# A change to a kernel

A Trainium2 kernel in Tile for eight cores. Each change is traced through the code before it is run; then its result is given, and at the end why.

## The inputs

From the reference program:

~~~python
kernel_name = 'mk_cond_seq_d2_seqx_r4_830f2a'
~~~

The reference program's inputs, by name, type and shape, before any split over the cores:

~~~text
x: bfloat16 [8, 512, 256]
cond_256: bfloat16 [8, 64]
L0_cond_attn_gamma_w: bfloat16 [256, 64]
L0_cond_attn_beta_w: bfloat16 [256, 64]
L0_cond_W_q: bfloat16 [256, 256]
L0_cond_W_k: bfloat16 [256, 256]
L0_cond_W_v: bfloat16 [256, 256]
L0_cond_W_o: bfloat16 [256, 256]
L0_cond_attn_alpha_w: bfloat16 [256, 64]
L0_cond_ffn_gamma_w: bfloat16 [256, 64]
L0_cond_ffn_beta_w: bfloat16 [256, 64]
L0_cond_gate_w: bfloat16 [1024, 256]
L0_cond_hidden_w: bfloat16 [1024, 256]
L0_cond_out_w: bfloat16 [256, 1024]
L0_cond_out_b: bfloat16 [256]
L0_cond_ffn_alpha_w: bfloat16 [256, 64]
L1_cond_norm_w: bfloat16 [256, 64]
L1_cond_up_w: bfloat16 [2048, 256]
L1_cond_down_w: bfloat16 [256, 1024]
~~~

## The kernel

This version passes the check below.

~~~python
from contextlib import ExitStack
import numpy as np
import concourse.bass as bass
import concourse.tile as tile
from concourse import mybir
from concourse.kernels.custom_comms.operand import get_peer_info
from concourse.libnrt import PhysicalAddress, logical_to_physical_core_id
from concourse.masks import make_identity
BF = mybir.dt.bfloat16
F16 = mybir.dt.float16
F32 = mybir.dt.float32
I32 = mybir.dt.int32
ALU = mybir.AluOpType
ACT = mybir.ActivationFunctionType
AX = mybir.AxisListType
ET = mybir.EngineType
P = 128
D = 256
H = 16
FF = 1024
EPS = 1e-6
MAGIC = float(0x5F3759DF)
def input_shard_spec():
    b = ("core_a", "core_b", "hbm")
    return {
        "x": (b, None, None), "cond_256": (b, None),
        "L0_cond_gate_w": (b, None), "L0_cond_hidden_w": (b, None), "L1_cond_up_w": (b, None),
        "L0_cond_out_w": (None, b), "L1_cond_down_w": (None, b),
    }
def kernel(tc, ins, outs):
    nc = tc.nc
    out = outs[0]
    PSUM = bass.MemoryType.PSUM
    mask_np = np.zeros((P, 2), np.float32)
    mask_np[:, 0] = ((np.arange(P) // 16) % 2 == 0)
    mask_np[:, 1] = ((np.arange(P) // 16) % 2 == 1)
    mask_d = nc.inline_tensor(mask_np)
    with (
        tc.sbuf_pool(name="cst", bufs=1) as cst,
        tc.sbuf_pool(name="wk", bufs=2) as wk,
        ExitStack() as es,
        ExitStack() as ms,
    ):
        ms.enter_context(tc.manual_schedule(engines={ET.PE, ET.Activation, ET.DVE, ET.SP, ET.Pool}))
        ybuf = cst.tile([P, 8, 4, D], BF, name="ybuf")
        gh = cst.tile([P, 8, 2, 2, P], BF, name="gh")
        od = cst.tile([P, 8, 2, D], BF, name="od")
        uT = cst.tile([P, 8, 2, D], BF, name="uT")
        cc = es.enter_context(tc.collective(replica_groups=[list(range(8))],
                                            shared_outs=[ybuf[:], gh[:], od[:], uT[:]], sems=7))
        ident = cst.tile([P, P], BF, name="ident")
        make_identity(nc, ident[:])
        warm = cst.tile([P, 4], F32, name="warm")
        nc.gpsimd.memset(warm[:], -0.5)
        def load(eng, n, shape, pat, **kw):
            t = cst.tile(shape, BF, name="n_" + n)
            eng.dma_start(t[:], ins[n].rearrange(pat, **kw))
            return t
        x_sb = cst.tile([P, 4, D], BF, name="x_sb")
        nc.sync.dma_start(x_sb[:], ins["x"][0].rearrange("(p q) d -> p q d", p=P))
        cond_names = [
            "L0_cond_attn_gamma_w", "L0_cond_attn_beta_w", "L0_cond_attn_alpha_w",
            "L0_cond_ffn_gamma_w", "L0_cond_ffn_beta_w", "L0_cond_ffn_alpha_w", "L1_cond_norm_w",
        ]
        cw = cst.tile([P, 7, 2, 64], BF, name="cw")
        tb = cst.tile([P, 64], BF, name="tb")
        mask = cst.tile([P, 2], F32, name="mask")
        wn = {}
        for i in range(2):
            nc.scalar.dma_start(cw[:, i], ins[cond_names[i]].rearrange("(c p) t -> p c t", p=P))
        nc.sync.dma_start(tb[:], ins["cond_256"][0:1, :].broadcast_to([P, 64]))
        for n in ("W_k", "W_q", "W_v"):
            wn[n] = load(nc.sync, "L0_cond_" + n, [P, 2, D], "(c p) i -> p c i", p=P)
        nc.gpsimd.dma_start(mask[:], mask_d[:, :])
        gs = load(nc.gpsimd, "L0_cond_gate_w", [P, D], "p i -> p i")
        hs = load(nc.gpsimd, "L0_cond_hidden_w", [P, D], "p i -> p i")
        os_ = load(nc.sync, "L0_cond_out_w", [P, 2, P], "(c p) i -> p c i", p=P)
        ds_ = load(nc.sync, "L1_cond_down_w", [P, 2, P], "(c p) i -> p c i", p=P)
        us = load(nc.sync, "L1_cond_up_w", [P, 2, D], "(c p) i -> p c i", p=P)
        for i in range(2, 7):
            nc.sync.dma_start(cw[:, i], ins[cond_names[i]].rearrange("(c p) t -> p c t", p=P))
        won = load(nc.sync, "L0_cond_W_o", [P, 2, D], "(c p) i -> p c i", p=P)
        outb = load(nc.sync, "L0_cond_out_b", [1, D], "(o d) -> o d", o=1)
        exps = cst.tile([P, 1], F32, name="exps")
        nc.scalar.activation(exps[:], warm[:, 0:1], ACT.Exp)
        ones_f = cst.tile([P, P], F32, name="ones_f")
        nc.vector.memset(ones_f[:], 1.0)
        ones_b = cst.tile([P, P], BF, name="ones_b")
        nc.vector.memset(ones_b[:], 1.0)
        vaug = cst.tile([P, 4, H, 17], BF, name="vaug")
        nc.vector.memset(vaug[:, :, :, 16:17], 1.0)
        wkM = cst.tile([P, 2, 2, D], BF, name="wkM")
        nc.vector.memset(wkM[:], 0.0)
        def rsqrt(dst, ss, n):
            v = wk.tile([P, n], F32, name=f"rs_v{n}")
            nc.gpsimd.tensor_scalar(v[:], ss, 1.0 / D, EPS, ALU.mult, ALU.add)
            nc.gpsimd.tensor_tensor(dst, v[:], warm[:, 0:n], ALU.pow)
        def sumsq_a(acc, src):
            j = wk.tile([P, D], BF, name="sqa")
            nc.scalar.activation(j[:], src, ACT.Square, accum_out=acc)
        def sumsq_v(acc, src):
            j = wk.tile([P, D], BF, name="sqj")
            nc.vector.scalar_tensor_tensor(j[:], src, 1.0, src, ALU.mult, ALU.mult, accum_out=acc)
        ss = cst.tile([P, 4], F32, name="ss1")
        for q in range(2):
            sumsq_v(ss[:, q : q + 1], x_sb[:, q])
        for q in range(2, 4):
            sumsq_a(ss[:, q : q + 1], x_sb[:, q])
        r1 = cst.tile([P, 4], F32, name="r1")
        rsqrt(r1[:], ss[:], 4)
        xn = cst.tile([P, 4, D], BF, name="xn")
        cv = cst.tile([P, 7, 2], F32, name="cv")
        def cond_vec(lo, hi, eng):
            n = 2 * (hi - lo)
            cprod = cst.tile([P, n, 64], F32, name=f"cprod{lo}")
            eng.tensor_tensor(
                cprod[:], cw[:, lo:hi].rearrange("p a c t -> p (a c) t"),
                tb[:].unsqueeze(1).broadcast_to([P, n, 64]), ALU.mult)
            return cprod
        def cond_red(cprod, lo, hi):
            nc.vector.tensor_reduce(cv[:, lo:hi].rearrange("p a c -> p (a c)"), cprod[:], AX.X, ALU.add)
        cond_red(cond_vec(0, 2, nc.vector), 0, 2)
        for q in range(4):
            nc.vector.tensor_scalar(xn[:, q], x_sb[:, q], r1[:, q : q + 1], None, ALU.mult)
        o_nat = cst.tile([P, 4, D], BF, name="o_nat")
        oT = cst.tile([P, 2, 512], BF, name="oT")
        hT = cst.tile([P, 2, 512], BF, name="hT")
        h2T = cst.tile([P, 2, 512], BF, name="h2T")
        h3T = cst.tile([P, 2, 512], BF, name="h3T")
        qT = cst.tile([P, 2, 512], BF, name="qT")
        kM = cst.tile([P, 2, 2, 512], BF, name="kM")
        x2 = cst.tile([P, 4, D], F32, name="x2")
        x3 = cst.tile([P, 4, D], F32, name="x3")
        yo = cst.tile([P, 4, D], BF, name="yo")
        aT = cst.tile([P, 8, 512], BF, name="aT")
        wT = {n: cst.tile([P, 2, D], BF, name="t" + n) for n in ("W_q", "W_k", "W_v")}
        woT = cst.tile([P, 2, D], BF, name="woT")
        wo_s = cst.tile([P, 2, D], BF, name="wo_s")
        dq = cst.tile([P, 8, D], F16, name="dq")
        dT = cst.tile([P, 8, D], BF, name="dT")
        owT = cst.tile([P, 8, D], BF, name="owT")
        arow = cst.tile([P, D], BF, name="arow")
        wm = cst.tile([P, 2], F32, name="wm")
        brow = cst.tile([1, D], BF, name="brow")
        def evac_v(dst, ps):
            nc.vector.tensor_copy(dst, ps)
        def evac_a(dst, ps):
            nc.scalar.copy(dst, ps)
        ident16 = cst.tile([P, P], F16, name="ident16")
        nc.gpsimd.tensor_copy(ident16[:], ident[:])
        def tr_blocks(pool, dst, srcs, evac, idn=None, dt=BF):
            ps = pool.tile([P, 8, P], dt, name="g")
            for i, s in enumerate(srcs):
                nc.tensor.transpose(ps[:, i], s, ident[:] if idn is None else idn)
            evac(dst, ps[:, 0 : len(srcs)])
        def w256(pool, src, dst, evac):
            tr_blocks(pool, dst[:].rearrange("p k (c o) -> p (k c) o", c=2),
                      [src[:, c, k * P : (k + 1) * P] for k in range(2) for c in range(2)], evac)
        def oT_half(pool, half):
            ps = pool.tile([P, 2, 2, P], BF, name="g")
            for c in range(2):
                for q in range(2):
                    nc.tensor.transpose(ps[:, c, q], o_nat[:, 2 * half + q, c * P : (c + 1) * P], ident[:])
            nc.vector.tensor_copy(oT[:, :, half * 256 : half * 256 + 256], ps[:].rearrange("p c q t -> p c (q t)"))
        def wo_half(pool, half):
            ps = pool.tile([P, 2, D], F32, name="g")
            for q in range(2):
                t = (2 * half + q) * P
                for k in range(2):
                    nc.tensor.matmul(ps[:, q], oT[:, k, t : t + P], woT[:, k], start=k == 0, stop=k == 1)
            nc.vector.tensor_tensor(x2[:, 2 * half : 2 * half + 2], ps[:], x_sb[:, 2 * half : 2 * half + 2], ALU.add)
        def norm_a(xin, half, act):
            s1 = wk.tile([P, 2], F32, name="s1")
            r = wk.tile([P, 2], F32, name="r")
            xnq = wk.tile([P, 2, D], BF, name="xnq")
            for q in range(2):
                (sumsq_a if act else sumsq_v)(s1[:, q : q + 1], xin[:, 2 * half + q])
            rsqrt(r[:], s1[:], 2)
            return xnq, r
        def norm_x(hold, xin, half):
            xnq, r = hold
            nc.gpsimd.tensor_scalar(xnq[:, 1], xin[:, 2 * half + 1], r[:, 1:2], 1.0, ALU.mult, ALU.mult)
            nc.vector.tensor_scalar(xnq[:, 0], xin[:, 2 * half], r[:, 0:1], None, ALU.mult)
        def norm_b(pool, hold, dst, half, gi, bi):
            xnq = hold[0]
            ps = pool.tile([P, 2, 2, P], BF, name="g")
            for c in range(2):
                for q in range(2):
                    nc.tensor.transpose(ps[:, c, q], xnq[:, q, c * P : (c + 1) * P], ident[:])
            for c in range(2):
                o_ = dst[:, c, half * 256 : half * 256 + 256]
                i_ = ps[:, c].rearrange("p q t -> p (q t)")
                if bi is not None:
                    nc.vector.tensor_scalar(o_, i_, cv[:, gi, c : c + 1], cv[:, bi, c : c + 1], ALU.mult, ALU.add)
                else:
                    nc.vector.tensor_scalar(o_, i_, cv[:, gi, c : c + 1], None, ALU.mult)
        def ffn1_f(pool, half, f):
            t = slice(half * 256, half * 256 + 256)
            ps = pool.tile([P, 2, 256], F32, name="g")
            for i in range(2):
                for k in range(2):
                    nc.tensor.matmul(ps[:, i], gh[:, f, i, k], h2T[:, k, t], start=k == 0, stop=k == 1)
            th = wk.tile([P, 256], F32, name="th")
            u = wk.tile([P, 256], BF, name="u")
            nc.scalar.activation(th[:], ps[:, 0], ACT.Tanh, scale=0.5)
            nc.vector.scalar_tensor_tensor(u[:], th[:], 1.0, ps[:, 0], ALU.add, ALU.mult)
            nc.vector.tensor_tensor(aT[:, f, t], u[:], ps[:, 1], ALU.mult)
        def ffn1_out(pool, q):
            ps = pool.tile([P, D], F32, name="g")
            t = q * P
            nc.tensor.matmul(ps[:], ones_b[0:1, :], brow[:], start=True, stop=False)
            for f in range(8):
                nc.tensor.matmul(ps[:], aT[:, f, t : t + P], owT[:, f], start=False, stop=f == 7)
            nc.vector.tensor_tensor(x3[:, q], ps[:], x2[:, q], ALU.add)
        with (
            tc.tile_pool(name="psS", bufs=2, space=PSUM) as psS,
            tc.tile_pool(name="psO", bufs=2, space=PSUM) as psO,
            tc.tile_pool(name="psG", bufs=2, space=PSUM) as psG,
            tc.sbuf_pool(name="pT", bufs=8) as ppT,
        ):
            def heat(n):
                dummy = psO.tile([P, P], F32, name="o")
                for _ in range(n):
                    nc.tensor.matmul(dummy[:], ident[:], ident[:], start=True, stop=True)
            heat(24)
            pw = psS.tile([P, 2, 4, 2, P], BF, name="s")
            for i, w in enumerate((wn["W_k"], wn["W_q"])):
                for k in range(2):
                    for c in range(2):
                        nc.tensor.transpose(pw[:, i, 2 * k + c, 0], w[:, c, k * P : (k + 1) * P], ident[:])
            for e in range(2):
                nc.scalar.copy(wkM[:, e].rearrange("p k (c g e d) -> p (k c) g e d", c=2, g=4, e=2)[:, :, :, e],
                               pw[:, 0, :, 0].rearrange("p a (g e d) -> p a g e d", g=4, e=2)[:, :, :, e])
            pv = psS.tile([P, 2, 4, 2, P], BF, name="s")
            for k in range(2):
                for c in range(2):
                    nc.tensor.transpose(pv[:, 0, 2 * k + c, 0], wn["W_v"][:, c, k * P : (k + 1) * P], ident[:])
            nc.vector.tensor_copy(wT["W_v"][:].rearrange("p k (c o) -> p (k c) o", c=2), pv[:, 0, :, 0])
            nc.scalar.copy(wT["W_q"][:].rearrange("p k (c o) -> p (k c) o", c=2), pw[:, 1, :, 0])
            gh_m = cst.tile([P, 4, P], BF, name="gh_m")
            od_m = cst.tile([P, 4, P], BF, name="od_m")
            up_m = cst.tile([P, 4, P], BF, name="up_m")
            def send(i, dst, src):
                inc = cc.remote_dma_broadcast_einops(dst, src, remote_sem=cc.sems[4 + i], repeat="R p f -> S p R f")
                cc.wait_inc(cc.sems[4 + i], inc, acquire=[dst])
            tr_blocks(psG, gh_m[:], [w[:, k * P : (k + 1) * P] for w in (gs, hs) for k in range(2)], evac_a)
            send(0, gh[:].rearrange("p r i k o -> p r (i k o)"), gh_m[:].rearrange("p a o -> p (a o)"))
            tr_blocks(psG, od_m[:], [w[:, c] for w in (os_, ds_) for c in range(2)], evac_a)
            send(1, od[:].rearrange("p r i o -> p r (i o)"), od_m[:].rearrange("p a o -> p (a o)"))
            ph = [psS.tile([P, 4, P], BF, name="s"), psO.tile([P, 4, P], BF, name="o")]
            for c in range(2):
                for q in range(4):
                    nc.tensor.transpose(ph[c][:, q], xn[:, q, c * P : (c + 1) * P], ident[:])
            hT4 = hT[:].rearrange("p c (q t) -> p c q t", q=4)
            nc.scalar.activation(hT4[:, 0], ph[0][:], ACT.Identity, bias=cv[:, 1, 0:1], scale=cv[:, 0, 0:1])
            nc.vector.tensor_scalar(hT4[:, 1], ph[1][:], cv[:, 0, 1:2], cv[:, 1, 1:2], ALU.mult, ALU.add)
            heat(13)
            def q_proj(pool, name, c, hf, evac):
                t = slice(hf * 256, hf * 256 + 256)
                ps = pool.tile([P, 256], F32, name=name)
                for k in range(2):
                    nc.tensor.matmul(ps[:], wT["W_q"][:, k, c * P : (c + 1) * P], hT[:, k, t], start=k == 0, stop=k == 1)
                evac(qT[:, c, t], ps[:])
            def k_proj(pool, name, c, e, t0, n, evac):
                t = slice(t0, t0 + n)
                ps = pool.tile([P, n], F32, name=name)
                for k in range(2):
                    nc.tensor.matmul(ps[:], wkM[:, e, k, c * P : (c + 1) * P], hT[:, k, t], start=k == 0, stop=k == 1)
                evac(kM[:, e, c, t], ps[:])
            def v_proj(g):
                ps = psG.tile([P, 2, D], F32, name="g")
                for i in range(2):
                    for k in range(2):
                        nc.tensor.matmul(ps[:, i], hT[:, k, (2 * g + i) * P : (2 * g + i + 1) * P], wT["W_v"][:, k],
                                         start=k == 0, stop=k == 1)
                nc.vector.tensor_copy(vaug[:, 2 * g : 2 * g + 2, :, 0:16], ps[:].rearrange("p a (h d) -> p a h d", h=H))
            k_proj(psG, "g", 0, 0, 0, 256, evac_v)
            k_proj(psG, "g", 0, 1, 0, 256, evac_a)
            q_proj(psO, "o", 0, 0, evac_v)
            def S_step(half, c, j0, kc):
                s = psS.tile([P, 2, 2, 256], F32, name="s")
                for e in range(2):
                    for i in range(2):
                        r = 32 * (j0 + i)
                        nc.tensor.matmul(s[:, i, e], kM[r : r + 32, e, c, kc * P : (kc + 1) * P],
                                         qT[r : r + 32, c, half * 256 : half * 256 + 256], start=True, stop=True)
                pt = ppT.tile([P, 2, 2, 256], BF, name="pt")
                nc.scalar.activation(pt[:], s[:], ACT.Exp, scale=0.25)
                return pt
            cur_o = [None]
            def AV_step(half, c, j0, kc, pt):
                if kc == 0:
                    cur_o[0] = psO.tile([P, 2, 4, 17], F32, name="o")
                o = cur_o[0]
                for i in range(2):
                    for e in range(2):
                        h = 8 * c + 2 * (j0 + i) + e
                        for q in range(2):
                            nc.tensor.matmul(o[:, q, 2 * i + e], pt[:, i, e, q * P : (q + 1) * P], vaug[:, kc, h],
                                             start=kc == 0 and i + e + q == 0, stop=kc == 3 and i + e + q == 3)
                if kc == 3:
                    h0 = 8 * c + 2 * j0
                    rec = wk.tile([P, 2, 4, 1], F32, name="rec")
                    nc.vector.reciprocal(rec[:], o[:, :, :, 16:17])
                    dst = o_nat[:, 2 * half : 2 * half + 2, h0 * 16 : h0 * 16 + 64].rearrange("p q (h d) -> p q h d", h=4)
                    nc.vector.tensor_tensor(dst, o[:, :, :, 0:16], rec[:].broadcast_to([P, 2, 4, 16]), ALU.mult)
            def down_a():
                wsum = cst.tile([P, 1], F32, name="wsum")
                nc.vector.tensor_reduce(wsum[:], od[:, :, 1], AX.XY, ALU.add, apply_absolute_value=True)
                hold["wsum"] = wsum
            def down_b():
                ps = psG.tile([P, 1], F32, name="g")
                nc.tensor.matmul(ps[:], ones_f[:], hold["wsum"][:], start=True, stop=True)
                nc.vector.tensor_scalar(wm[:, 0:1], ps[:], 1.0 / (D * FF), 1e-5, ALU.mult, ALU.max)
                nc.vector.reciprocal(wm[:, 1:2], wm[:, 0:1])
            def down_c():
                nc.vector.tensor_scalar(dq[:], od[:, :, 1], wm[:, 1:2], 1536.0, ALU.mult, ALU.add)
                nc.vector.tensor_scalar(dq[:], dq[:], 1537.0, 1535.0, ALU.min, ALU.max)
                nc.vector.tensor_scalar(dT[:], dq[:], -1536.0, None, ALU.add)
            def cond_a():
                hold["cp"] = cond_vec(2, 7, nc.gpsimd)
            def cond_b():
                cond_red(hold["cp"], 2, 7)
                nc.vector.tensor_scalar(cv[:, 6], cv[:, 6], 1.0, None, ALU.add)
                for c in range(2):
                    nc.gpsimd.tensor_scalar(wo_s[:, c], won[:, c], cv[:, 2, c : c + 1], 1.0, ALU.mult, ALU.mult)
                dg = cst.tile([P, 2, P], BF, name="dg")
                for c in range(2):
                    nc.vector.tensor_scalar(dg[:, c], ident[:], cv[:, 5, c : c + 1], None, ALU.mult)
                hold["dg"] = dg
            def alpha_row():
                ps = psG.tile([P, D], F32, name="g")
                for c in range(2):
                    nc.tensor.matmul(ps[:, c * P : (c + 1) * P], ones_b[:], hold["dg"][:, c], start=True, stop=True)
                nc.vector.tensor_scalar(arow[:], ps[:], 0.5, None, ALU.mult)
                nc.vector.scalar_tensor_tensor(brow[:], arow[0:1, :], 2.0, outb[:], ALU.mult, ALU.mult)
                nc.gpsimd.tensor_tensor(owT[:], od[:, :, 0], arow[:].unsqueeze(1).broadcast_to([P, 8, D]), ALU.mult)
            def up_send():
                tr_blocks(psG, up_m[:], [us[:, a, k * P : (k + 1) * P] for k in range(2) for a in range(2)], evac_v)
                send(2, uT[:].rearrange("p r k o -> p r (k o)"), up_m[:].rearrange("p a o -> p (a o)"))
            hold = {}
            def f_norm_a(key, xin, half):
                hold[key] = norm_a(xin, half, False)
            def heat_g(n):
                dummy = psO.tile([P, P], F32, name="o")
                for _ in range(n):
                    nc.tensor.matmul(dummy[:], ident[:], ident[:], start=True, stop=True)
            hA = lambda: heat_g(7)
            h = lambda n: lambda: heat_g(n)
            fill = {
                0: [lambda: k_proj(psG, "g", 0, 0, 256, 256, evac_v), lambda: k_proj(psG, "g", 0, 1, 256, 256, evac_v), h(4)],
                1: [lambda: v_proj(0), lambda: v_proj(1), cond_a],
                2: [lambda: k_proj(psG, "g", 1, 0, 0, 512, evac_v), lambda: k_proj(psG, "g", 1, 1, 0, 512, evac_v)],
                3: [lambda: q_proj(psG, "g", 1, 0, evac_v), up_send, h(4)],
                4: [cond_b, h(9)],
                5: [lambda: q_proj(psG, "g", 0, 1, evac_v), lambda: q_proj(psG, "g", 1, 1, evac_v), h(4)],
                6: [alpha_row, lambda: w256(psG, wo_s, woT, evac_v), h(5)],
                7: [down_a, h(9)],
                8: [h(9)],
                9: [lambda: wo_half(psG, 0), lambda: f_norm_a("n2", x2, 0), lambda: norm_x(hold["n2"], x2, 0), h(4)],
                10: [down_b, h(9)],
                11: [lambda: norm_b(psG, hold["n2"], h2T, 0, 3, 4), h(6), down_c],
                12: [lambda: ffn1_f(psG, 0, 0), lambda: ffn1_f(psG, 0, 1)],
                13: [lambda: ffn1_f(psG, 0, 2), lambda: ffn1_f(psG, 0, 3)],
                14: [lambda: ffn1_f(psG, 0, 4), lambda: ffn1_f(psG, 0, 5)],
                15: [lambda: ffn1_f(psG, 0, 6), lambda: ffn1_f(psG, 0, 7)],
            }
            steps = [(half, c, j0, kc) for half in range(2) for c in range(2) for j0 in (0, 2) for kc in range(4)]
            pend = []
            def flush(n):
                while len(pend) > n:
                    st, pt = pend.pop(0)
                    AV_step(*st, pt)
            for pi in range(16):
                cur = [(st, S_step(*st)) for st in steps[2 * pi : 2 * pi + 2]]
                if pi == 9:
                    oT_half(psG, 0)
                if pi > 2:
                    flush(0)
                for fn in fill[pi]:
                    fn()
                if pi == 2:
                    flush(0)
                pend += cur
            st = {}
            def f2_gate(q):
                gl = wk.tile([P, 2, 512], BF, name="gl")
                psg = psS.tile([P, 2, 512], F32, name="s")
                for n in range(2):
                    for k in range(2):
                        nc.tensor.matmul(psg[:, n], h3T[:, k, q * P : (q + 1) * P],
                                         uT[:, 4 + 2 * n : 6 + 2 * n, k], start=k == 0, stop=k == 1)
                nc.scalar.activation(gl[:], psg[:], ACT.Gelu)
                st[q] = gl
            def f2_val(q, via_act=False):
                gl = st[q]
                hq = wk.tile([P, 2, 512], BF, name="hq")
                psv = psS.tile([P, 2, 512], F32, name="s")
                for n in range(2):
                    for k in range(2):
                        nc.tensor.matmul(psv[:, n], h3T[:, k, q * P : (q + 1) * P],
                                         uT[:, 2 * n : 2 * n + 2, k], start=k == 0, stop=k == 1)
                if via_act:
                    vb = wk.tile([P, 2, 512], BF, name="vb")
                    nc.scalar.copy(vb[:], psv[:])
                    psv = vb
                st[q] = (gl, psv, hq)
            def f2_mul(q):
                gl, psv, hq = st[q]
                nc.vector.tensor_tensor(hq[:], psv[:], gl[:], ALU.mult)
            def f2_max(q):
                hq = st[q][2]
                am = wk.tile([P, 1], F32, name="am")
                nc.vector.tensor_reduce(am[:], hq[:].rearrange("p a b -> p (a b)"), AX.X, ALU.max, apply_absolute_value=True)
                st[q] = (hq, am)
            def f2_q(q):
                hq, am = st[q]
                sc = wk.tile([P, 2], F32, name="sc")
                nc.vector.tensor_scalar(sc[:, 1:2], am[:], 1e-5, 1.0 / 127.0, ALU.max, ALU.mult)
                nc.vector.reciprocal(sc[:, 0:1], sc[:, 1:2])
                qi = wk.tile([P, 8, P], F16, name="qi")
                nc.vector.tensor_scalar(qi[:].rearrange("p a b -> p (a b)"), hq[:].rearrange("p a b -> p (a b)"),
                                        sc[:, 0:1], 1536.0, ALU.mult, ALU.add)
                dsc = wk.tile([P, 1], F32, name="dsc")
                nc.vector.tensor_tensor(dsc[:], sc[:, 1:2], wm[:, 0:1], ALU.mult)
                st[q] = (qi, dsc)
            def f2_tr(q):
                qi, dsc = st[q]
                pst = psG.tile([P, 8, P], F16, name="g")
                for f in range(8):
                    nc.tensor.transpose(pst[:, f], qi[:, f], ident16[:])
                qT2 = wk.tile([P, 8, P], BF, name="qT2")
                nc.scalar.activation(qT2[:], pst[:], ACT.Copy, bias=-1536.0)
                st[q] = (qT2, dsc)
            def f2_down(q):
                qT2, dsc = st[q]
                psy = psO.tile([P, D], F32, name="o")
                for f in range(8):
                    nc.tensor.matmul(psy[:], qT2[:, f], dT[:, f], start=f == 0, stop=f == 7)
                nc.vector.scalar_tensor_tensor(yo[:, q], psy[:], dsc[:], x3[:, q], ALU.mult, ALU.add)
            def sums(xin, q, act):
                s1 = wk.tile([P, 1], F32, name="s1q", bufs=4)
                (sumsq_a if act else sumsq_v)(s1[:], xin[:, q])
                return s1
            def rs(s1):
                r = wk.tile([P, 1], F32, name="rq", bufs=4)
                rsqrt(r[:], s1[:], 1)
                return r
            def xnorm(xin, q, r, eng):
                t = wk.tile([P, D], BF, name="xq", bufs=4)
                if eng is nc.scalar:
                    nc.scalar.mul(t[:], xin[:, q], r[:])
                else:
                    eng.tensor_scalar(t[:], xin[:, q], r[:], 1.0, ALU.mult, ALU.mult)
                return t
            def norm_T(t, dst, q, gi, bi, act):
                ps = psG.tile([P, 2, P], BF, name="g")
                for c in range(2):
                    nc.tensor.transpose(ps[:, c], t[:, c * P : (c + 1) * P], ident[:])
                for c in range(2):
                    d_ = dst[:, c, q * P : (q + 1) * P]
                    g_, b_ = cv[:, gi, c : c + 1], cv[:, bi, c : c + 1] if bi is not None else 0.0
                    if act:
                        nc.scalar.activation(d_, ps[:, c], ACT.Identity, bias=b_, scale=g_)
                    elif bi is None:
                        nc.vector.tensor_scalar(d_, ps[:, c], g_, None, ALU.mult)
                    else:
                        nc.vector.tensor_scalar(d_, ps[:, c], g_, b_, ALU.mult, ALU.add)
            def ffn1_b(f):
                t = slice(256, 512)
                ps = (psG if f % 2 else psO).tile([P, 2, 256], F32, name="g" if f % 2 else "o")
                for i in range(2):
                    for k in range(2):
                        nc.tensor.matmul(ps[:, i], gh[:, f, i, k], h2T[:, k, t], start=k == 0, stop=k == 1)
                th = wk.tile([P, 256], F32, name="th")
                u = wk.tile([P, 256], BF, name="u")
                hb = wk.tile([P, 256], BF, name="hb")
                nc.scalar.activation(th[:], ps[:, 0], ACT.Tanh, scale=0.5)
                nc.scalar.copy(hb[:], ps[:, 1])
                nc.vector.scalar_tensor_tensor(u[:], th[:], 1.0, ps[:, 0], ALU.add, ALU.mult)
                nc.gpsimd.tensor_tensor(aT[:, f, t], u[:], hb[:], ALU.mult)
            def heat_s(n):
                dummy = psS.tile([P, 512], F32, name="s")
                for _ in range(n):
                    nc.tensor.matmul(dummy[:], ident[:], hT[:, 0], start=True, stop=True)
            ffn1_out(psG, 0)
            s0 = sums(x3, 0, False)
            ffn1_out(psG, 1)
            s1 = sums(x3, 1, False)
            r0, r1_ = rs(s0), rs(s1)
            flush(0)
            nc.scalar.activation(exps[:], warm[:, 0:1], ACT.Gelu)
            t0 = xnorm(x3, 0, r0, nc.vector)
            t1 = xnorm(x3, 1, r1_, nc.gpsimd)
            oT_half(psG, 1)
            norm_T(t0, h3T, 0, 6, None, True)
            wo_half(psG, 1)
            f2_gate(0)
            norm_T(t1, h3T, 1, 6, None, True)
            s2, s3 = sums(x2, 2, True), sums(x2, 3, True)
            r2, r3 = rs(s2), rs(s3)
            f2_val(0)
            t2 = xnorm(x2, 2, r2, nc.vector)
            t3 = xnorm(x2, 3, r3, nc.vector)
            f2_mul(0)
            f2_gate(1)
            norm_T(t2, h2T, 2, 3, 4, True)
            norm_T(t3, h2T, 3, 3, 4, False)
            ffn1_b(0)
            ffn1_b(1)
            f2_val(1, True)
            ffn1_b(2)
            f2_max(0)
            ffn1_b(3)
            f2_q(0)
            ffn1_b(4)
            f2_tr(0)
            ffn1_b(5)
            f2_mul(1)
            ffn1_b(6)
            ffn1_b(7)
            f2_down(0)
            ffn1_out(psG, 2)
            s2 = sums(x3, 2, True)
            ffn1_out(psG, 3)
            s3 = sums(x3, 3, True)
            r2, r3 = rs(s2), rs(s3)
            f2_max(1)
            t2 = xnorm(x3, 2, r2, nc.vector)
            t3 = xnorm(x3, 3, r3, nc.vector)
            heat_s(4)
            norm_T(t2, h3T, 2, 6, None, True)
            f2_gate(2)
            norm_T(t3, h3T, 3, 6, None, False)
            f2_q(1)
            f2_val(2)
            f2_tr(1)
            f2_gate(3)
            f2_mul(2)
            f2_val(3, True)
            f2_down(1)
            f2_max(2)
            f2_q(2)
            f2_mul(3)
            heat_s(2)
            f2_tr(2)
            f2_max(3)
            f2_q(3)
            f2_down(2)
            heat_s(2)
            f2_tr(3)
            f2_down(3)
            ms.close()
        for arm in tc.SwitchCoreId([ET.Pool, ET.SP], n=256):
            r = arm.logical % 8
            base = arm.logical - r
            addr = [PhysicalAddress.from_phys(logical_to_physical_core_id(base + k, arm.node_id_4), node_id=arm.node_id_4)
                    for k in range(8)]
            if r == 0:
                total = sum(bin(get_peer_info(addr[k], addr[0]).peer_dma_mask).count("1") for k in range(1, 8))
                cc.wait_entry_barrier(synchronizes=[ybuf[:]])
                for q in range(4):
                    nc.sync.dma_start(out[0].rearrange("(p q) d -> p q d", p=P)[:, q], yo[:, q])
                    cc.wait_inc(cc.sems[q], total, acquire=[ybuf[:, :, q]])
                    nc.sync.dma_start(out[1:8].rearrange("b (p q) d -> p b q d", p=P)[:, :, q], ybuf[:, 1:8, q])
            else:
                peer = get_peer_info(addr[r], addr[0])
                for q in range(4):
                    cc.remote_dma(ybuf[:, r, q], yo[:, q], remote_sem=cc.sems[q], pid=peer.peer_pid, routing_id=peer.peer_routing_id,
                                  dma_engine_mask=peer.peer_dma_mask)
~~~

## The check

Each version is built for the chip and then run in the instruction-level simulator with its race detector on. The run must end, and the outputs must be finite and agree with the reference within bounds. A version can fail by a data race, a semaphore race, a deadlock, NaN or inf, wrong values, a read of memory that it has not written, or a refusal by the build. The simulator fills memory that was never written with NaN and refuses most reads of bytes that still belong to an earlier tile. Tile gives a tile its slot at its first write; tiles of one tag take their slots in the order in which the code first writes them, while other ready work may be reordered; a deadlock over slots is found when the kernel is built.

## Change 1, to the kernel above

~~~diff
--- before.py
+++ after.py
@@ -19,7 +19,7 @@
 H = 16
 FF = 1024
 EPS = 1e-6
-MAGIC = float(0x5F3759DF)
+SAFE = 60.0
 def input_shard_spec():
     b = ("core_a", "core_b", "hbm")
     return {
@@ -31,10 +31,7 @@
     nc = tc.nc
     out = outs[0]
     PSUM = bass.MemoryType.PSUM
-    mask_np = np.zeros((P, 2), np.float32)
-    mask_np[:, 0] = ((np.arange(P) // 16) % 2 == 0)
-    mask_np[:, 1] = ((np.arange(P) // 16) % 2 == 1)
-    mask_d = nc.inline_tensor(mask_np)
+    hm_d = nc.inline_tensor((np.arange(P)[:, None] // 16 == np.arange(8)[None, :]).astype(np.float32))
     with (
         tc.sbuf_pool(name="cst", bufs=1) as cst,
         tc.sbuf_pool(name="wk", bufs=2) as wk,
@@ -64,14 +61,14 @@
         ]
         cw = cst.tile([P, 7, 2, 64], BF, name="cw")
         tb = cst.tile([P, 64], BF, name="tb")
-        mask = cst.tile([P, 2], F32, name="mask")
+        hm = cst.tile([P, 8], F32, name="hm")
         wn = {}
         for i in range(2):
             nc.scalar.dma_start(cw[:, i], ins[cond_names[i]].rearrange("(c p) t -> p c t", p=P))
         nc.sync.dma_start(tb[:], ins["cond_256"][0:1, :].broadcast_to([P, 64]))
         for n in ("W_k", "W_q", "W_v"):
             wn[n] = load(nc.sync, "L0_cond_" + n, [P, 2, D], "(c p) i -> p c i", p=P)
-        nc.gpsimd.dma_start(mask[:], mask_d[:, :])
+        nc.gpsimd.dma_start(hm[:], hm_d[:, :])
         gs = load(nc.gpsimd, "L0_cond_gate_w", [P, D], "p i -> p i")
         hs = load(nc.gpsimd, "L0_cond_hidden_w", [P, D], "p i -> p i")
         os_ = load(nc.sync, "L0_cond_out_w", [P, 2, P], "(c p) i -> p c i", p=P)
@@ -338,6 +335,32 @@
             def up_send():
                 tr_blocks(psG, up_m[:], [us[:, a, k * P : (k + 1) * P] for k in range(2) for a in range(2)], evac_v)
                 send(2, uT[:].rearrange("p r k o -> p r (k o)"), up_m[:].rearrange("p a o -> p (a o)"))
+            fb = cst.tile([P, 2, 2, 512], BF, name="fb")
+            mx = cst.tile([P, 2, 2], F32, name="mx")
+            def pmax(o_, a, b):
+                nc.gpsimd.tensor_tensor(o_, a, b, ALU.abs_max)
+            def bound_k():
+                pmax(fb[:, 1, 0], kM[:, 0, 0], kM[:, 1, 0])
+                pmax(fb[:, 1, 1], kM[:, 0, 1], kM[:, 1, 1])
+            def bound_q():
+                pmax(fb[:, 0, :, 0:256], qT[:, :, 0:256], qT[:, :, 256:512])
+                pmax(fb[:, 1, :, 0:256], fb[:, 1, :, 0:256], fb[:, 1, :, 256:512])
+            def bound_f():
+                for n in (128, 64):
+                    pmax(fb[:, :, :, 0:n], fb[:, :, :, 0:n], fb[:, :, :, n : 2 * n])
+            def bound_a():
+                nc.vector.tensor_reduce(mx[:], fb[:, :, :, 0:64], AX.X, ALU.max, apply_absolute_value=True)
+                prod = cst.tile([P, 2], F32, name="prod")
+                nc.vector.tensor_tensor(prod[:], mx[:, 0], mx[:, 1], ALU.mult)
+                hold["prod"] = prod
+            def bound_b():
+                ps = psG.tile([1, 2, 8], F32, name="g")
+                for c in range(2):
+                    nc.tensor.matmul(ps[:, c], hold["prod"][:, c : c + 1], hm[:], start=True, stop=True)
+                bm = cst.tile([1, 1], F32, name="bm")
+                nc.vector.tensor_reduce(bm[:], ps[:], AX.XY, ALU.max)
+                nc.vector.tensor_scalar(flag[:], bm[:], SAFE / 0.25, None, ALU.is_gt)
+            flag = cst.tile([1, 1], I32, name="flag")
             hold = {}
             def f_norm_a(key, xin, half):
                 hold[key] = norm_a(xin, half, False)
@@ -356,12 +379,12 @@
                 5: [lambda: q_proj(psG, "g", 0, 1, evac_v), lambda: q_proj(psG, "g", 1, 1, evac_v), h(4)],
                 6: [alpha_row, lambda: w256(psG, wo_s, woT, evac_v), h(5)],
                 7: [down_a, h(9)],
-                8: [h(9)],
+                8: [bound_k, h(9)],
                 9: [lambda: wo_half(psG, 0), lambda: f_norm_a("n2", x2, 0), lambda: norm_x(hold["n2"], x2, 0), h(4)],
-                10: [down_b, h(9)],
+                10: [down_b, bound_q, bound_f, h(9)],
                 11: [lambda: norm_b(psG, hold["n2"], h2T, 0, 3, 4), h(6), down_c],
-                12: [lambda: ffn1_f(psG, 0, 0), lambda: ffn1_f(psG, 0, 1)],
-                13: [lambda: ffn1_f(psG, 0, 2), lambda: ffn1_f(psG, 0, 3)],
+                12: [bound_a, lambda: ffn1_f(psG, 0, 0), lambda: ffn1_f(psG, 0, 1)],
+                13: [bound_b, lambda: ffn1_f(psG, 0, 2), lambda: ffn1_f(psG, 0, 3)],
                 14: [lambda: ffn1_f(psG, 0, 4), lambda: ffn1_f(psG, 0, 5)],
                 15: [lambda: ffn1_f(psG, 0, 6), lambda: ffn1_f(psG, 0, 7)],
             }
@@ -551,6 +574,49 @@
             f2_tr(3)
             f2_down(3)
             ms.close()
+            redo = nc.values_load(flag[0:1, 0:1], engines=(ET.PE, ET.Activation, ET.DVE, ET.Pool),
+                                  skip_runtime_bounds_check_because="a comparison wrote 0 or 1")
+            with tc.If(redo != 0):
+                for q in range(4):
+                    for hd in range(H):
+                        c, e, r0 = hd // 8, hd % 2, 32 * ((hd % 8) // 2)
+                        s = psS.tile([P, 512], F32, name="s")
+                        nc.tensor.matmul(s[:], qT[r0 : r0 + 32, c, q * P : (q + 1) * P], kM[r0 : r0 + 32, e, c, :],
+                                         start=True, stop=True)
+                        mx = wk.tile([P, 2], F32, name="rmx")
+                        nc.vector.tensor_reduce(mx[:, 0:1], s[:], AX.X, ALU.max)
+                        nc.vector.tensor_scalar(mx[:, 1:2], mx[:, 0:1], -0.25, None, ALU.mult)
+                        pe_ = wk.tile([P, 512], BF, name="pe_")
+                        nc.scalar.activation(pe_[:], s[:], ACT.Exp, bias=mx[:, 1:2], scale=0.25)
+                        pst = psG.tile([P, 4, P], BF, name="g")
+                        for kc in range(4):
+                            nc.tensor.transpose(pst[:, kc], pe_[:, kc * P : (kc + 1) * P], ident[:])
+                        pq = wk.tile([P, 4, P], BF, name="pq")
+                        nc.vector.tensor_copy(pq[:], pst[:])
+                        o = psO.tile([P, 17], F32, name="o")
+                        for kc in range(4):
+                            nc.tensor.matmul(o[:], pq[:, kc], vaug[:, kc, hd], start=kc == 0, stop=kc == 3)
+                        rec = wk.tile([P, 1], F32, name="rrec")
+                        nc.vector.reciprocal(rec[:], o[:, 16:17])
+                        nc.vector.tensor_scalar(o_nat[:, q, hd * 16 : hd * 16 + 16], o[:, 0:16], rec[:], None, ALU.mult)
+                for half in range(2):
+                    oT_half(psG, half)
+                    wo_half(psG, half)
+                    hn = norm_a(x2, half, False)
+                    norm_x(hn, x2, half)
+                    norm_b(psG, hn, h2T, half, 3, 4)
+                    for f in range(8):
+                        ffn1_f(psG, half, f)
+                    for q in (2 * half, 2 * half + 1):
+                        ffn1_out(psG, q)
+                        norm_T(xnorm(x3, q, rs(sums(x3, q, False)), nc.vector), h3T, q, 6, None, False)
+                        f2_gate(q)
+                        f2_val(q)
+                        f2_mul(q)
+                        f2_max(q)
+                        f2_q(q)
+                        f2_tr(q)
+                        f2_down(q)
         for arm in tc.SwitchCoreId([ET.Pool, ET.SP], n=256):
             r = arm.logical % 8
             base = arm.logical - r
~~~

### Trace

1. Hunks in order.
 - `MAGIC` goes and `SAFE = 60.0` comes.
 - The inline `mask_np` [128,2] becomes `hm_d` [128,8]; tile `mask` becomes `hm`, with the same Pool DMA.
 - New functions `pmax`, `bound_k/q/f/a/b` use tiles `fb` [P,2,2,512] BF, `mx`, `prod`, `bm`, `flag` [1,1] I32 and one psG "g" tile [1,2,8] F32.
 - `fill` entries 8, 10, 12 and 13 gain calls.
 - After `ms.close()` come `nc.values_load(flag...)` and `tc.If(redo != 0)`, which redo attention and everything after it, with new wk tags `rmx`, `pe_`, `pq`, `rrec`, and tags "s", "g", "o" in PSUM.

2. Removed names. Is `MAGIC` or `mask` still read? `rsqrt` uses `ALU.pow` with `warm`, not MAGIC. `mask[` appears only in the removed DMA; `dma_engine_mask` and `peer_dma_mask` are other names. No reader is left behind.

3. `hm`. The value is 1 where p // 16 equals the column: 8 groups of 16 partitions, one per head of a 128-row half `c`. The DMA fills all 128x8 F32 elements and the only reader is the matmul in `bound_b`; Tile orders that pair.

4. Definition order. `bound_b` names `flag` and `bound_a` names `hold`, both assigned below the functions. The functions run only from the `fill` loop, later still. The loop inside the If rebinds `mx`, which `bound_a` closes over, but `bound_a` ran at `pi == 12`. `r0`, `s`, `o`, `c`, `e` are rebound too; the helpers called later take parameters or use their own loop names. Closed.

5. `bound_k` at pi=8 reads `kM[:, 0, 0]`, `kM[:, 1, 0]`, `kM[:, 0, 1]`, `kM[:, 1, 1]`, each [P,512]. Writers: c=0 columns 0..255 before the loop, 256..511 in fill 0, c=1 in fill 2. All precede pi=8 in program order. Since one of e=0 and e=1 is zero on each row, the abs maximum is |k|. Output `fb[:, 1, c]` covers all 512 columns.

6. `bound_q` at pi=10. `qT` is written for (c=0,h=0) before the loop, (1,0) in fill 3, and (0,1),(1,1) in fill 5. Complete. `fb[:, 0, :, 0:256]` is written; `fb[:, 0, :, 256:512]` never is. Does anything read that NaN half? The second `pmax` reads only index 1 there. `bound_f` with n=128 reads columns 0..255, with n=64 reads 0..127, and `bound_a` reads 0..63. All were written.

7. Legality on Pool. Operands are SBUF BF only, so the Trainium skill's ban on GpSimd in PSUM is respected. Each in-place output coincides with its first input, and the second input is a disjoint column range. Every core touches its own partitions, so one Pool instruction reading another core's partitions does not arise. The [P,2,2,n] view has at most three free dimensions, and the first two merge (strides 1024 and 512). Is `ALU.abs_max` accepted for a Pool tensor_tensor? The Trainium skill does not say; nothing printed refuses it, so it stays a small residual risk.

8. `bound_a`: a DVE reduce of [P,2,2,64] over X into [P,2,2] F32, with the same max and absolute flags as `f2_max`. `prod` = mx[:,0]*mx[:,1], [P,2]: q side times k side per c. Partitions line up, because row p of half c is the same head element in q and k.

9. `bound_b`: lhsT `prod[:, c:c+1]` is [128,1], rhs `hm` is [128,8], output [1,8]; both F32, as in `down_b`. The second `start=True` clears bits in the same bank, yet neither column group accumulates afterwards, so the data of c=0 remains. The reduce over XY reads exactly the 16 written values. The compare against 240 gives 0 or 1, converted into I32. `flag` is written unconditionally.

10. Manual schedule cycle? PE at fill 13 needs DVE `prod` (fill 12), which needs Pool `bound_f` (fill 10), which needs Pool `bound_k` (fill 8). Pool in between does `rsqrt` and `norm_x` for n2, needing DVE work of fill 9. Each edge points back in program order. The new "g" tile is released by its DVE reduce before the next two "g" tiles are needed. No cycle.

11. PSUM and SBUF space. Tag sizes keep their maxima: "s" 4 KiB x 2 = 4 banks, "o" 2, "g" 2, total 8. The new uses are [P,512] F32 at 2 KiB, [P,4,P] BF at 1 KiB, [P,17] F32 and the [1,2,8] F32 tile of `bound_b`. SBUF grows by about 8.2 KiB (fb 4 KiB, `pe_` and `pq` 2 KiB each). Large tiles: shared 40 KiB, `aT` 8 KiB, pT 16 KiB, the rest of cst near 80 KiB, wk some 35 KiB. That lies below 208 KiB.

12. Branch condition. `values_load` reads `flag[0:1, 0:1]` on PE, Activation, DVE and Pool. Instructions in the body: matmul and transpose (PE), activations (ACT), copies (DVE), `rsqrt` and `norm_x` (Pool). Is SP used? No `dma_start` occurs in `oT_half`, `wo_half`, `norm_a`, `ffn1_f`, `ffn1_out` or the f2 functions. The engine list covers the body. SP then reads `yo` after the If; the last writer is `f2_down` on DVE either before or inside it, and Tile generates that wait.

13. Body values, if taken. hd=0: c=0, e=0, r0=0. hd=7: c=0, e=1, r0=96. hd=15: c=1, e=1, r0=96. This inverts `h = 8 * c + 2 * (j0 + i) + e`. The s tile is queries x 512 keys from 32 rows of both operands, starting at the same partition. Bias -0.25*max with scale 0.25 gives exponents at most 0. Four BF transposes give keys x queries, and `vaug[:, kc, hd]` matches key block kc. Division by column 16 follows, and the destination is columns hd*16. Normalising removes the shift, so the result agrees with the first path when that path is finite.

14. Row tiles. Consecutive heads change r0, for example hd=1 at 0 and hd=2 at 32. The Trainium skill warns of two row tiles writing one PSUM bank at once. Successive `s` tiles take two different slots of two banks; reuse follows the readers of the older tile. Closed.

15. Slots inside the If, outside manual order. Live tiles at each program point: "s" one or two, "g" one, "o" one, `gl`, `hq`, `qi`, `sc`, `dsc`, `qT2` one each, `xq` one of 4. At the earliest unscheduled instruction every earlier tile of the tag has its last use behind it, so a slot can come free. No tile from before the If is read later by its wk or PSUM handle, since each `st[q]` is refilled first by `f2_gate(q)`.

16. Rest of the body: `x2` is rebuilt from the untouched `x_sb`; `woT`, `gh`, `owT`, `brow`, `dT`, `wm`, `uT` are only read. `ffn1_out` for q = 2*half needs `aT` over that half's columns, written by the eight `ffn1_f(psG, half, f)`. `yo[:, q]` is rewritten for all four q.

17. Weighing. No unwritten read, misplaced index or cyclic wait was found. Residual doubts are builder acceptance of `abs_max` on Pool and of the If directly after the manual schedule. The riskiest new access is the `yo` read after a conditional write, closed by Tile's tracking of the `f2_down` write against `nc.sync.dma_start(..., yo[:, q])`. The forecast is a pass whether or not the branch is taken.

Verdict before the run: it passes the check (chance of passing: 73 in 100).

### Result

The version was refused by the build.

~~~text
AssertionError: tensor_tensor on nc.gpsimd: abs_max with in0 dt.bfloat16, in1 dt.bfloat16 and out dt.bfloat16 has no Pool-engine datapath: with a floating-point out the Pool engine runs only pow, or add, subtract and mult on floating-point inputs (neuron-cc: NCC_IBIR766 "the Pool engine only supports pow/add/subtract/mult for float TensorTensor", or NCC_IXCG966 / NCC_IXCG083 when in0 is a 32- or 64-bit integer); use nc.vector.tensor_tensor
~~~

## Trying a fix

The message refuses `abs_max` as a `tensor_tensor` on `nc.gpsimd` with both inputs and the output bfloat16: for a floating-point output Pool runs only pow, add, subtract and mult. The added line `nc.gpsimd.tensor_tensor(o_, a, b, ALU.abs_max)` in `pmax` sets it off. Its operands are views of `kM`, `qT` and `fb`, all declared `BF`, and the first call traced is in `bound_k`, from fill entry 8. Step 7 raised this question but left it as a small risk. All six folds, two each in `bound_k`, `bound_q` and `bound_f`, pass through `pmax`, so a repair must supply an engine that has the operation. The message names `nc.vector.tensor_tensor`. Changing `pmax` mends every call and keeps the bound. The other Pool `tensor_tensor` calls use `mult` or `pow`.

~~~diff
--- before.py
+++ after.py
@@ -339,5 +339,5 @@
             mx = cst.tile([P, 2, 2], F32, name="mx")
             def pmax(o_, a, b):
-                nc.gpsimd.tensor_tensor(o_, a, b, ALU.abs_max)
+                nc.vector.tensor_tensor(o_, a, b, ALU.abs_max)
             def bound_k():
                 pmax(fb[:, 1, 0], kM[:, 0, 0], kM[:, 1, 0])
~~~

The folds now run on the engine that the message names. All operands lie in SBUF and start at partition 0, in-place outputs coincide exactly with their first input, and no tile or space is added. The six instructions enter the DVE order after the writers of `kM` and `qT`, so no wait turns backward. The remaining risk is a fault that the first refusal hid, in the integer `flag`, `values_load` or the body of the If. Chance of passing: 77 in 100.

The patched version stopped with an error in the simulator.

~~~text
concourse.bass_interp.WorkerFailure: Worker process crashed during simulation: 1 (exit code 1), 3 (exit code 1), 4 (exit code 1), 5 (exit code 1), 6 (exit code 1), 8 (exit code 1)
Worker 1 raised NotImplementedError: DVE TensorTensor out=[dt.bfloat16@fb_319_set+1024:[[2048, 128], [1, 512]]] in=[dt.bfloat16@kM_189_set:[[2048, 128], [1, 512]], dt.bfloat16@kM_189_set+1024:[[2048, 128], [1, 512]]] op=AluOpType.abs_max  layer=timed_kernel: abs_max has no VectorE implementation on trn2 (neuron-cc rejects it); use GpSimd
(The other workers' errors are in this exception's `raised`, and on stderr.)
~~~

### A second try, on top of the first

The first refusal is gone, but the first patch fell short: its engine has no `abs_max` either. The new message stops the first fold of `bound_k`, with inputs at `kM` offsets 0 and 1024 elements (`kM[:, 0, 0]`, `kM[:, 1, 0]`) and output at `fb` offset 1024 (`fb[:, 1, 0]`), because VectorE has no `abs_max` on trn2. Its advice, GpSimd, is what the build refused for bfloat16. The fault is thus the operation chosen in `pmax`, for all six folds. A repair must supply the per-row maximum of absolute values by legal means. `wkM` is zero outside its own half, so of `kM[:, 0]` and `kM[:, 1]` one is exactly zero on each row, and a Pool `add` recovers k. `tensor_reduce` with `apply_absolute_value=True`, as in `f2_max`, then covers all 512 columns.

~~~diff
--- before.py
+++ after.py
@@ -336,19 +336,14 @@
                 tr_blocks(psG, up_m[:], [us[:, a, k * P : (k + 1) * P] for k in range(2) for a in range(2)], evac_v)
                 send(2, uT[:].rearrange("p r k o -> p r (k o)"), up_m[:].rearrange("p a o -> p (a o)"))
-            fb = cst.tile([P, 2, 2, 512], BF, name="fb")
+            fb = cst.tile([P, 2, 512], BF, name="fb")
             mx = cst.tile([P, 2, 2], F32, name="mx")
-            def pmax(o_, a, b):
-                nc.vector.tensor_tensor(o_, a, b, ALU.abs_max)
             def bound_k():
-                pmax(fb[:, 1, 0], kM[:, 0, 0], kM[:, 1, 0])
-                pmax(fb[:, 1, 1], kM[:, 0, 1], kM[:, 1, 1])
+                for c in range(2):
+                    nc.gpsimd.tensor_tensor(fb[:, c], kM[:, 0, c], kM[:, 1, c], ALU.add)
             def bound_q():
-                pmax(fb[:, 0, :, 0:256], qT[:, :, 0:256], qT[:, :, 256:512])
-                pmax(fb[:, 1, :, 0:256], fb[:, 1, :, 0:256], fb[:, 1, :, 256:512])
+                nc.vector.tensor_reduce(mx[:, 0], qT[:], AX.X, ALU.max, apply_absolute_value=True)
             def bound_f():
-                for n in (128, 64):
-                    pmax(fb[:, :, :, 0:n], fb[:, :, :, 0:n], fb[:, :, :, n : 2 * n])
+                nc.vector.tensor_reduce(mx[:, 1], fb[:], AX.X, ALU.max, apply_absolute_value=True)
             def bound_a():
-                nc.vector.tensor_reduce(mx[:], fb[:, :, :, 0:64], AX.X, ALU.max, apply_absolute_value=True)
                 prod = cst.tile([P, 2], F32, name="prod")
                 nc.vector.tensor_tensor(prod[:], mx[:, 0], mx[:, 1], ALU.mult)
~~~

No `abs_max` remains. Pool runs only a bfloat16 `add`, and both reductions use a form that `f2_max` already runs. Each writes two values of `mx`, so `bound_a` finds all four. `fb` shrinks from 4 KiB to 2 KiB per partition, and every element read is written. The Pool adds need only earlier writes, and the reductions follow them in program order, so no cycle arises. What remains is a fault hidden so far in `flag`, its load or the If body. Chance of passing: 78 in 100.

The patched version passed the check.

The pass confirms that the bound builds and runs without `abs_max`. It does not show whether the If body was taken, and the patched version was not run on a chip. The patch cures the fault and gives up the pairwise folds on Pool; only the add of the two `kM` planes stays there. The first try's "must supply an engine that has the operation" is false: another operation serves.

## Why change 1 failed

The deciding rule is that an ALU operation must exist on the engine for that instruction and those dtypes. The build's message gives Pool's list for a floating-point output, and the simulator's message rules the same operation out for a VectorE `tensor_tensor` on trn2. An absolute maximum is still available inside a reduction, through `apply_absolute_value=True`. Before the change the Pool `tensor_tensor` calls used only `ALU.pow` and `ALU.mult`, and absolute values were taken only in the DVE reductions of `down_a` and `f2_max`.

On a chip. The build refuses this version, so no program exists and nothing reaches a chip.

The trace in hindsight. Step 7 went wrong. It asked "Is `ALU.abs_max` accepted for a Pool tensor_tensor?" and let the question stay "a small residual risk" because "nothing printed refuses it". The comparison open to it was the passing kernel's Pool `tensor_tensor` calls: `ALU.pow` in `rsqrt`, `ALU.mult` in `cond_vec`, `alpha_row` and `ffn1_b`. Step 8 compared its reduction with `f2_max`, where the flags match, but that vouches for the reduction and not for an elementwise `abs_max` on either engine. The exact limits come from the two messages.

Step 17 repeated the doubt but named the `yo` read as the riskiest new access, when the untried operation was the thing to fear, and the forecast was a pass at 73.

Step 11 is rough in its totals: the growth of about 8.2 KiB holds, but its remaining `cst` and `wk` figures were estimated, not added.

To carry over. When a change gives `nc.gpsimd.tensor_tensor` a new ALU operation on floating-point tiles, check it against pow, add, subtract and mult. An elementwise `abs_max` cannot simply move to `nc.vector.tensor_tensor` either. Where only the maximum along the free dimension is wanted, as here, `nc.vector.tensor_reduce` with `apply_absolute_value=True` can supply it.
